# A change to a kernel

A Trainium2 kernel in raw Bass. Each change is traced through the code before it is run; then its result is given, and at the end why.

## The inputs

From the reference program:

~~~python
kernel_name = 'mk_vit_tower_cls_d1_tok_img1024_r4_d450f7'
~~~

The reference program's inputs, by name, type and shape:

~~~text
x: float32 [128, 3, 224, 224]
cls_tok: float32 [1, 1, 256]
L0_tok_W: float32 [256, 768]
L0_tok_b: float32 [256]
L0_attn_W_DQ: float32 [128, 16]
L0_attn_W_UQ: float32 [16, 128]
L0_attn_W_DKV: float32 [256, 16]
L0_attn_W_UKV: float32 [32, 256]
L0_attn_W_QR: float32 [64, 16]
L0_attn_W_KR: float32 [64, 16]
L0_attn_W_O: float32 [16, 16]
L0_attn_q_norm_w: float32 [16]
L0_attn_k_norm_w: float32 [16]
L0_ffn_cn_w1: float32 [256, 256]
L0_ffn_cn_b1: float32 [256]
L0_ffn_cn_w2: float32 [256, 128]
L0_ffn_cn_b2: float32 [128]
L0_ffn_cn_w3: float32 [128, 64]
L0_ffn_cn_b3: float32 [64]
L0_ffn_cn_w4: float32 [64, 1]
L0_ffn_cn_b4: float32 [1]
L0_ffn_gc_w1: float32 [256, 128]
L0_ffn_gc_b1: float32 [128]
L0_ffn_gc_w2: float32 [128, 64]
L0_ffn_gc_b2: float32 [64]
L0_ffn_gc_w3: float32 [64, 1]
L0_ffn_gc_b3: float32 [1]
L0_ffn_adaptive_range: float32 [1]
~~~

## The kernel

This version passes the check below. Parts that the changes do not touch are left out, as marked.

~~~python
from contextlib import ExitStack
import concourse.bass as bass
# ... lines 3 to 8 stand in the diff
P = 128
D = 256
FT = D // P
H = 16
HD = D // H
SLOT = 32
HG = H // 4
LN_EPS = 1e-5
RMS_EPS = 1.1920929e-07
NEG = -1e30
CYCLES = 3
Q, K, V, R = range(4)
def build(nc, a, out):
    B, _, KT, NP = a["x"].shape
    T = NP + 1
    TS = [P, T - P]
    T1 = TS[1]
# ... lines 26 to 29 left out
    N2 = 2 * T
    h1_dram = nc.dram_tensor("h1_scratch", (B, T, D), F32, kind="Internal").ap()
    ctx = ExitStack()
    with ctx:
        def sb(name, shape, dt=F32):
            return ctx.enter_context(nc.sbuf_tensor(name, shape, dt))
        def sem(name):
            return ctx.enter_context(nc.semaphore(name))
        ps = ctx.enter_context(nc.psum_tensor("ps", [P, 8, 512], F32))
        w_tok = sb("w_tok", [P, KT, D])
        tok_add = sb("tok_add", [P, 2, D])
        w_qkv = sb("w_qkv", [P, 4, 8, HD])
        wk_row = sb("wk_row", [P, HD])
        wq_col = sb("wq_col", [P, 1])
# ... lines 44 to 50 stand in the diff
        wdkv = sb("wdkv", [P, 2, HD])
        wukvT = sb("wukvT", [P, 2, 2 * HD])
        wqr = sb("wqr", [NR, HD])
# ... lines 54 to 57 left out
        cn_w1 = sb("cn_w1", [P, FT, F1])
# ... lines 59 to 74 left out
        sign = sb("sign", [P, 1])
        c_tf = sb("c_tf", [P, 1])
        c_gf = sb("c_gf", [P, 1])
# ... lines 78 to 83 stand in the diff
        rstd = sb("rstd", [P, 2, 1])
        hn = sb("hn", [P, 2, D])
        hnT = sb("hnT", [P, FT, T])
# ... lines 87 to 96 stand in the diff
        ctxT = sb("ctxT", [P, HG, T])
        rden = sb("rden", [P, 2, H])
        att = sb("att", [P, 2, D])
        hl = sb("hl", [P, 2, 2, 2, D])
        hk = sb("hk", [P, 2, 2, 2, D])
# ... lines 102 to 105 left out
        hn2 = sb("hn2", [P, 2, 4, D])
        X = sb("X", [P, 2, FT, N2])
        gsum = sb("gsum", [P, 2, FT, 2])
# ... lines 109 to 112 left out
        a1 = sb("a1", [P, 2, F1 // P, N2])
        a2 = sb("a2", [F2, 2, N2])
        a3 = sb("a3", [F3, 2, N2])
        th = sb("th", [P, 2, N2])
        cs = sb("cs", [P, 2, N2])
# ... lines 118 to 123 stand in the diff
        s_cv = sem("dve_constants")
        s_pw = sem("weight_products_ready")
        s_pwc = sem("weight_products_copied")
        x_loaded = [sem("x_loaded0"), sem("x_loaded1")]
        h1_stored = [sem("h1_stored0"), sem("h1_stored1")]
        tok_done = sem("tok_done")
        h_ready = sem("h_ready")
# ... lines 131 to 133 left out
        rstd_done = sem("rstd_done")
        hn_ready = sem("hn_ready")
        hnT_done = sem("hnT_transposed")
        hnT_ready = sem("hnT_ready")
        qkv_done = sem("qkv_done")
# ... lines 139 to 145 stand in the diff
        k_ready = sem("k_ready")
        qk_transposed = sem("qk_transposed")
        qT_ready = sem("qT_ready")
        kT_ready = sem("kT_ready")
        s_done = sem("scores_done")
        s_max = sem("scores_max")
        mx_transposed = sem("mx_transposed")
        mx_added = sem("mx_added")
# ... lines 154 to 157 left out
        ctx0_ready = sem("ctx0_ready")
        ctx1_ready = sem("ctx1_ready")
        ctx_transposed = sem("ctx_transposed")
        rden_done = sem("rden_done")
        att_ready = sem("att_ready")
        h1_ready = sem("h1_ready")
# ... lines 164 to 195 left out
            (gc_b3[:, 0:1], a["gc_b3"].partition_broadcast(P)),
            (ar[:], a["ar"].partition_broadcast(P)),
        ]
# ... lines 199 to 211 stand in the diff
        def _(sp):
            for dst, src in small_w:
                sp.dma_start(dst, src).then_inc(s_w, 16)
            sp.wait_ge(s_cv, 2)
            for dst, src in small_q:
                sp.dma_start(dst, src).then_inc(s_w, 16)
            sp.wait_ge(s_w, N_W - 16)
            sp.dma_start(tok_add[0:1, 0, :], a["cls"]).then_inc(s_w, 16)
            def load_x(m, par):
# ... lines 221 to 229 stand in the diff
            for n in range(8):
                sp.dma_start(w_qkv[HD * n:HD * n + HD, :, n, :], small[:, :, :]).then_inc(s_blk, 16)
            with sp.Fori(0, B // 2 - 1) as i:
                for par in range(2):
                    sp.wait_ge(tok_done, i * 4 + 2 * par + 2)
                    load_x(i * 2 + 2 + par, par)
                    store_h1(i * 2 + par, par)
            store_h1(B - 2, 0)
            store_h1(B - 1, 1)
            for par in range(2):
                sp.wait_ge(h1_stored[par], 16 * B)
            def load2(dst, i, c, s):
                for t in range(2):
                    src = h1_dram[:, t * P:t * P + TS[t], :].rearrange("(g n) p d -> g p n d", n=2)
                    sp.dma_start(dst[0:TS[t], c, t, :, :], src[i * 2 + c]).then_inc(s[c], 16)
# ... lines 245 to 252 left out
            if B > 4:
                with sp.Fori(0, B // 4 - 1) as i:
                    for c in range(2):
                        sp.wait_ge(hn2_ready[c], i * 4 + 4)
                        load2(hl, i + 1, c, hl_loaded)
                    for c in range(2):
                        store_out(i, c)
                        sp.wait_ge(out_stored[c], i * 32 + 32)
                        load2(hk, i + 1, c, hk_loaded)
            for c in range(2):
                store_out(B // 4 - 1, c)
            for c in range(2):
                sp.wait_ge(out_stored[c], 32 * (B // 4))
        @block.gpsimd
        def _(pool):
            g = nc.gpsimd
            g.memset(ident[:], 0.0).then_inc(s_cp, 1)
            g.memset(mask0[:], 0.0).then_inc(s_cp, 1)
# ... lines 271 to 283 stand in the diff
                pool.wait_ge(semaphore, value).then_inc(pool_waits, 1)
            def norm(m, t):
                M = TS[t]
                n = m * 2 + t + 1
                wait(mv_ready, n)
# ... lines 289 to 314 stand in the diff
                pool.wait_ge(qk_normed, n)
                k = qkv[:M, par, t, K, :, 0:HD]
                wk = wk_row[:M, :].rearrange("p (o d) -> p o d", o=1).to_broadcast([M, H, HD])
                g.tensor_tensor(k, k, wk, ALU.mult).then_inc(kw_done, 1)
                pool.wait_ge(kw_done, n)
                g.tensor_tensor(k, k, qkv[:M, par, t, R, :, 0:HD], ALU.add).then_inc(k_ready, 1)
            def select(m, i):
                wait(e_done, m * 12 + 3 * i + 2)
                v = p0[:, i, :, 0:P]
                g.affine_select(out=v, in_=v, compare_op=ALU.is_ge, fill=0.0, base=0,
                                pattern=[[0, HG], [1, P]], channel_multiplier=-1).then_inc(m_done, 1)
                wait(e_done, m * 12 + 3 * i + 3)
                v = p1[:T1, i, :, :]
                g.affine_select(out=v, in_=v, compare_op=ALU.is_ge, fill=0.0, base=0,
                                pattern=[[0, HG], [1, T1]], channel_multiplier=-1).then_inc(m_done, 1)
            def residual(m, par):
# ... lines 331 to 363 stand in the diff
                    wait(mv2_ready[c], i * 4 + 2 * t + 2)
                    g.tensor_scalar(ve2[:M, c, 2 * t:2 * t + 2], mv2[:M, c, 2 * t:2 * t + 2, 1], LN_EPS, None,
                                    ALU.add).then_inc(ve2_done[c], 1)
                    pool.wait_ge(ve2_done[c], i * 2 + t + 1)
                    g.tensor_tensor(rstd2[:M, c, 2 * t:2 * t + 2], ve2[:M, c, 2 * t:2 * t + 2],
                                    power[:M, 0:2], ALU.pow).then_inc(rstd2_done[c], 1)
                    wait(rstd2_done[c], i * 2 + t + 1)
# ... lines 371 to 391 left out
        def _(act):
            s = nc.scalar
            def copy(o, i_):
                return s.activation(o, i_, ACT.Copy)
            def exps(m, i):
                for jj in range(2):
                    act.wait_ge(t_done, m * 12 + 3 * i + jj + 1)
                    s.activation(p0[:, i, 2 * jj:2 * jj + 2, :],
                                 ps[:, TT[jj], 0:N2].rearrange("p (a b) -> p a b", b=T),
                                 ACT.Exp).then_inc(e_done, 1)
# ... lines 402 to 446 stand in the diff
                    copy(X[:, c, f, :], ps[:, 4 * c + f, 0:N2]).then_inc(x_ready[c], 1)
            def gnet(i, c):
                act.wait_ge(g_done[c], i * 3 + 1)
                s.activation(ga1[:, c, :], ps[:G1, 4 * c + 3, 0:2], ACT.Gelu, bias=gc_b1[:, 0:1],
                             scale=1.0 / T).then_inc(g_ready[c], 1)
                act.wait_ge(g_done[c], i * 3 + 2)
                s.activation(ga2[:, c, :], ps[:G2, 4 * c + 3, 0:2], ACT.Gelu, bias=gc_b2[:, 0:1])\
# ... lines 454 to 457 left out
            def layer(i, c, cyc, l):
                n = (i * CYCLES + cyc) * 5
                if l == 0:
                    for mt in range(2):
                        act.wait_ge(l_done[c], n + mt + 1)
                        s.activation(a1[:, c, mt, :], ps[:, 4 * c + mt, 0:N2], ACT.Gelu,
                                     bias=cn_b1[:, mt:mt + 1]).then_inc(l_ready[c], 1)
# ... lines 465 to 486 left out
        def _(dve):
            v = nc.vector
            v.memset(w_qkv[:], 0.0).then_inc(s_cv, 1)
            v.memset(wq_col[:], 0.0).then_inc(s_cv, 1)
# ... lines 491 to 502 stand in the diff
            v.tensor_scalar(cn_b4[:, 1:2], cn_b4[:, 0:1], 0.5, None, ALU.mult)
            v.tensor_scalar(gc_b3[:, 1:2], gc_b3[:, 0:1], 0.5, None, ALU.mult)
            v.tensor_scalar(c_tf[:], sign[:], ar[:, 0:1], 0.3, ALU.mult, ALU.mult).then_inc(s_cv, 1)
            v.tensor_scalar(c_gf[:], sign[:], ar[:, 0:1], 0.7, ALU.mult, ALU.mult).then_inc(s_cv, 1)
            v.tensor_scalar(c_base[:], sign[:], 0.1, None, ALU.mult).then_inc(s_cv, 1)
            dve.wait_ge(s_pw, 4)
            v.tensor_copy(small[:, Q, :], ps[:HD, 0, 0:HD]).then_inc(s_pwc, 1)
            v.tensor_copy(small[:, K, :], ps[:HD, 1, 0:HD]).then_inc(s_pwc, 1)
            v.tensor_copy(a_v[:], ps[:HD, 2, 0:HD]).then_inc(s_pwc, 1)
            v.tensor_copy(small[:, R, :], ps[:HD, 3, 0:HD]).then_inc(s_pwc, 1)
            dve.wait_ge(s_pw, 5)
            v.tensor_copy(small[:, V, :], ps[:HD, 4, 0:HD]).then_inc(s_pwc, 1)
# ... lines 515 to 521 stand in the diff
                n = m * 2 + t + 1
                dve.wait_ge(h_ready, n)
# ... lines 524 to 538 stand in the diff
                M = TS[t]
                dve.wait_ge(rs_ready, m * 2 + t + 1)
                qk = qkv[:M, par, t, Q:K + 1, :, 0:HD]
                r = rs[:M, t, :].rearrange("p (s h o) -> p s h o", s=2, o=1).to_broadcast([M, 2, H, HD])
                v.tensor_tensor(qk, qk, r, ALU.mult).then_inc(qk_normed, 1)
            def ctx0(m):
# ... lines 545 to 559 stand in the diff
                    if later(m, 1):
                        dve.wait_ge(h1_ready, m * 2 + t - 1)
# ... lines 562 to 601 stand in the diff
                    dve.wait_ge(hl_loaded[c], i * 32 + 32)
                    for n in range(2):
                        k = 2 * t + n
# ... lines 605 to 607 left out
            def gsums(i, c):
                dve.wait_ge(x_ready[c], i * 2 + 2)
                v.tensor_reduce(gsum[:, c, :, :], X[:, c, :, :].rearrange("p f (n t) -> p (f n) t", t=T), AX.X,
                                ALU.add).then_inc(gsum_ready[c], 1)
# ... lines 612 to 650 left out
        def _(pe):
            t_ = nc.tensor
            pe.wait_ge(s_w, N_W)
            t_.matmul(ps[:HD, 0, 0:HD], wdq[:], wuqT[:], start=True, stop=True).then_inc(s_pw, 1)
            for c in range(2):
                mm = t_.matmul(ps[:HD, 1, 0:HD], wdkv[:, c, :], wukvT[:, c, 0:HD], start=c == 0, stop=c == 1)
            mm.then_inc(s_pw, 1)
            for c in range(2):
                mm = t_.matmul(ps[:HD, 2, 0:HD], wukvT[:, c, HD:2 * HD], wdkv[:, c, :], start=c == 0, stop=c == 1)
            mm.then_inc(s_pw, 1)
# ... lines 661 to 700 stand in the diff
                for jj in range(2):
                    if again:
# ... lines 703 to 715 stand in the diff
                if jj == 0:
                    pe.wait_ge(m_done, m * 8 + 8)
                for j2 in range(2):
                    j = 2 * jj + j2
                    for i in range(4):
                        t_.matmul(ps[SLOT * i:SLOT * i + SLOT, W[1 - jj], j2 * T:j2 * T + T],
                                  qkv[:, par, 0, V, 4 * j + i, :], p0[:, i, j, :], start=True, stop=False,
                                  tile_position=(0, SLOT * i))
                    for i in range(4):
                        mm = t_.matmul(ps[SLOT * i:SLOT * i + SLOT, W[1 - jj], j2 * T + P:j2 * T + T],
                                       qkv[:T1, par, 1, V, 4 * j + i, :], p1[:T1, i, j, :], start=False, stop=True,
# ... lines 727 to 827 stand in the diff
                        M = TS[t]
                        if f == 0:
                            pe.wait_ge(hn2_ready[c], i * 4 + 2 * t + 2)
                        for n in range(2):
                            mm = t_.transpose(ps[:, 4 * c + f, n * T + t * P:n * T + t * P + M],
                                              hn2[:M, c, 2 * t + n, f * P:f * P + P], ident[:M, :M])
                    mm.then_inc(x_done[c], 1)
            def gnet(i, c):
                b = 4 * c + 3
                pe.wait_ge(gsum_ready[c], i + 1)
                for f in range(FT):
                    mm = t_.matmul(ps[:G1, b, 0:2], gc_w1[:, f, :], gsum[:, c, f, :], start=f == 0, stop=f == FT - 1)
                mm.then_inc(g_done[c], 1)
                pe.wait_ge(g_ready[c], i * 3 + 1)
                t_.matmul(ps[:G2, b, 0:2], gc_w2[:], ga1[:, c, :], start=True, stop=True).then_inc(g_done[c], 1)
                pe.wait_ge(g_ready[c], i * 3 + 2)
                t_.matmul(ps[:, b, 0:2], gc_w3r[:], ga2[:, c, :], start=True, stop=True).then_inc(g_done[c], 1)
            def layer(i, c, cyc, l):
                n = (i * CYCLES + cyc) * 5
                if l == 0:
                    for mt in range(2):
# ... lines 849 to 853 left out
                        for f in range(FT):
                            mm = t_.matmul(ps[:, 4 * c + mt, 0:N2], cn_w1[:, f, mt * P:mt * P + P], X[:, c, f, :],
# ... lines 856 to 900 left out
def kernel(**inputs):
# ... lines 902 to 907 left out
    B, C, Hh, Ww = x.shape
    S = 16
    gh, gw = Hh // S, Ww // S
    KT = C * S * S // P
# ... lines 912 to 939 left out
~~~

## The check

Each version is built for the chip and then run in the instruction-level simulator with its race detector on. The run must end, and the outputs must be finite and agree with the reference within bounds. A version can fail by a data race, a semaphore race, a deadlock, NaN or inf, wrong values, a read of memory that it has not written, or a refusal by the build. The simulator fills memory that was never written with NaN and refuses most reads of bytes that still belong to an earlier tile. The race detector takes semaphore waits and drains, with what follows from them, as order. Queue order serves between TensorE's matmuls and transposes, except in the row-tile case below; on another engine it does not order a compute instruction's write after an earlier compute instruction's read, whatever the distance. It also counts as data races, when nothing orders them, two engines on one PSUM bank and 32-partition quadrant, reads included; two matmuls from different row tiles of one tiling mode into one bank and quadrant; and two Pool instructions in which different Q7 cores both read or both write the same 16 partitions, the cores being counted from each operand's start partition. A wait on an engine's compute instruction covers its earlier compute instructions. Most reads of SBUF or PSUM bytes last written under another tensor's name are refused, padding included.

## Change 1, to the kernel above

~~~diff
--- before.py
+++ after.py
@@ -3,6 +3,7 @@
 from concourse import mybir
 F32 = mybir.dt.float32
 BF16 = mybir.dt.bfloat16
+F32R = mybir.dt.float32r
 ALU = mybir.AluOpType
 ACT = mybir.ActivationFunctionType
 AX = mybir.AxisListType
@@ -44,7 +45,8 @@
         ident = sb("ident", [P, P])
         ident_b = sb("ident_b", [P, P], BF16)
         mask0 = sb("mask0", [P, 4, P], BF16)
-        mask1 = sb("mask1", [P, 2, T], BF16)
+        mask1 = sb("mask1", [P, 2, T1 + 1], BF16)
+        rms_eps = sb("rms_eps", [P, 1])
         power = sb("power", [P, 2 * H])
         wdq = sb("wdq", [DL, HD])
         wuqT = sb("wuqT", [DL, HD])
@@ -78,6 +80,7 @@
         c_base = sb("c_base", [P, 1])
         xb = sb("xb", [P, 2, KT, T])
         h = sb("h", [P, 2, 2, D])
+        h1 = sb("h1", [P, 2, 2, D])
         st = sb("st", [P, 2, 6])
         mv = sb("mv", [P, 2, 2])
         ve = sb("ve", [P, 2, 1])
@@ -87,10 +90,12 @@
         qkv = sb("qkv", [P, 2, 2, 4, H, SLOT])
         sq = sb("sq", [P, 2, 2, H, HD])
         ss = sb("ss", [P, 2, 2 * H])
-        se = sb("se", [P, 2, 2 * H])
+        ls = sb("ls", [P, 2, 2 * H])
         rs = sb("rs", [P, 2, 2 * H])
-        qT = sb("qT", [P, 2, HG, T])
-        kT = sb("kT", [P, 2, HG, T])
+        qT = sb("qT", [P, HG, T])
+        kT = sb("kT", [P, HG, T])
+        qR = sb("qR", [P, HG, T + 1], F32R)
+        kR = sb("kR", [P, HG, T + 1], F32R)
         mx = sb("mx", [P, 2, H, SLOT])
         p0 = sb("p0", [P, 4, HG, T])
         p1 = sb("p1", [P, 4, HG, T1])
@@ -118,6 +123,8 @@
         u0 = sb("u0", [P, 2, N2])
         u1 = sb("u1", [P, 2, N2])
         SA, SB, TT, TK, W = 0, (1, 2), (3, 4), 5, (6, 7)
+        KB = (TK, W[1])
+        WQ = ((W[0], W[1]), (W[1], W[0]))
         s_w = sem("weights_loaded")
         s_blk = sem("qkv_blocks_loaded")
         s_cp = sem("pool_constants")
@@ -139,7 +146,7 @@
         qkv_ready = sem("qkv_ready")
         sq_ready = sem("sq_ready")
         ss_ready = sem("ss_ready")
-        se_done = sem("se_done")
+        ls_ready = sem("log_ready")
         rs_ready = sem("rs_ready")
         qk_normed = sem("qk_normed")
         kw_done = sem("kw_done")
@@ -199,13 +206,13 @@
         small_q = [(wq_col[SLOT * i:SLOT * i + HD, :], a["wq"].rearrange("(p o) -> p o", o=1))
                    for i in range(4)]
         N_W = 16 * (len(small_w) + len(small_q) + 1)
-        def images(eng, both, first, last):
-            first()
-            both(1, 1)
+        def images(eng, step):
+            step(0, 0, True, False)
+            step(1, 1, True, True)
             with eng.Fori(0, B // 2 - 1) as i:
-                both(i * 2 + 2, 0)
-                both(i * 2 + 3, 1)
-            last(B - 1, 1)
+                step(i * 2 + 2, 0, True, True)
+                step(i * 2 + 3, 1, True, True)
+            step(B, 0, False, True)
         def later(m, n):
             return not isinstance(m, int) or m >= n
         @block.sync
@@ -221,9 +228,9 @@
                 sp.dma_start(xb[:, par, :, 1:T], a["x"][m]).then_inc(x_loaded[par], 16)
             def store_h1(m, par):
                 sp.wait_ge(h1_ready, m * 2 + 1)
-                sp.dma_start(h1_dram[m, 0:P, :], h[:, par, 0, :]).then_inc(h1_stored[par], 16)
+                sp.dma_start(h1_dram[m, 0:P, :], h1[:, par, 0, :]).then_inc(h1_stored[par], 16)
                 sp.wait_ge(h1_ready, m * 2 + 2)
-                sp.dma_start(h1_dram[m, P:T, :], h[0:T1, par, 1, :]).then_inc(h1_stored[par], 16)
+                sp.dma_start(h1_dram[m, P:T, :], h1[0:T1, par, 1, :]).then_inc(h1_stored[par], 16)
             load_x(0, 0)
             load_x(1, 1)
             sp.wait_ge(s_pwc, 5)
@@ -271,13 +278,14 @@
             g.memset(mask1[:], 0.0).then_inc(s_cp, 1)
             g.memset(sign[:], 1.0).then_inc(s_cp, 1)
             g.memset(power[:], -0.5).then_inc(s_cp, 1)
-            pool.wait_ge(s_cp, 5)
+            g.memset(rms_eps[:], RMS_EPS).then_inc(s_cp, 1)
+            pool.wait_ge(s_cp, 6)
             g.affine_select(out=ident[:], in_=ident[:], compare_op=ALU.not_equal, fill=1.0, base=0,
                             pattern=[[-1, P]], channel_multiplier=1).then_inc(s_cp, 1)
             g.affine_select(out=mask0[:], in_=mask0[:], compare_op=ALU.is_ge, fill=NEG, base=0,
                             pattern=[[0, 4], [-1, P]], channel_multiplier=1).then_inc(s_cp, 1)
-            g.affine_select(out=mask1[:], in_=mask1[:], compare_op=ALU.is_ge, fill=NEG, base=P,
-                            pattern=[[0, 2], [-1, T]], channel_multiplier=1).then_inc(s_cp, 1)
+            g.affine_select(out=mask1[:], in_=mask1[:], compare_op=ALU.is_ge, fill=NEG, base=0,
+                            pattern=[[0, 2], [-1, T1 + 1]], channel_multiplier=1).then_inc(s_cp, 1)
             g.affine_select(out=sign[:], in_=sign[:], compare_op=ALU.is_ge, fill=-1.0, base=P // 2 - 1,
                             pattern=[[0, 1]], channel_multiplier=-1).then_inc(s_cp, 1)
             def wait(semaphore, value):
@@ -289,26 +297,6 @@
                 g.tensor_scalar(ve[:M, t, :], mv[:M, t, 1:2], LN_EPS, None, ALU.add).then_inc(ve_done, 1)
                 pool.wait_ge(ve_done, n)
                 g.tensor_tensor(rstd[:M, t, :], ve[:M, t, :], power[:M, 0:1], ALU.pow).then_inc(rstd_done, 1)
-            def norm_apply(m, par, t):
-                M = TS[t]
-                wait(rstd_done, m * 2 + t + 1)
-                g.tensor_scalar(hn[:M, t, :], h[:M, par, t, :], mv[:M, t, 0:1], rstd[:M, t, :],
-                                ALU.subtract, ALU.mult).then_inc(hn_ready, 1)
-            def squares(m, par, t):
-                M = TS[t]
-                pool.wait_ge(qkv_ready, m * 4 + 2 * t + 2)
-                if later(m, 1):
-                    pool.wait_ge(ss_ready, m * 2 - 1 + t)
-                g.tensor_tensor(sq[:M, t], qkv[:M, par, t, Q:K + 1, :, 0:HD], qkv[:M, par, t, Q:K + 1, :, 0:HD],
-                                ALU.mult).then_inc(sq_ready, 1)
-            def rms(m, t):
-                M = TS[t]
-                n = m * 2 + t + 1
-                wait(ss_ready, n)
-                g.tensor_scalar(se[:M, t, :], ss[:M, t, :], 1.0 / HD, RMS_EPS, ALU.mult, ALU.add)\
-                 .then_inc(se_done, 1)
-                pool.wait_ge(se_done, n)
-                g.tensor_tensor(rs[:M, t, :], se[:M, t, :], power[:M, :], ALU.pow).then_inc(rs_ready, 1)
             def k_sum(m, par, t):
                 M = TS[t]
                 n = m * 2 + t + 1
@@ -331,33 +319,28 @@
                 for t in range(2):
                     M = TS[t]
                     pool.wait_ge(att_ready, m * 2 + t + 1)
-                    g.tensor_tensor(h[:M, par, t, :], h[:M, par, t, :], att[:M, t, :], ALU.add)\
+                    if later(m, 2):
+                        pool.wait_ge(h1_stored[par], m * 16 - 16 * par)
+                    g.tensor_tensor(h1[:M, par, t, :], h[:M, par, t, :], att[:M, t, :], ALU.add)\
                      .then_inc(h1_ready, 1)
-            def stage(m, par, both=True):
-                for t in range(2):
-                    norm(m, t)
-                for t in range(2):
-                    norm_apply(m, par, t)
-                if both:
-                    select(m - 1, 0)
-                    select(m - 1, 1)
-                squares(m, par, 0)
-                rms(m, 0)
-                squares(m, par, 1)
-                k_sum(m, par, 0)
-                rms(m, 1)
-                if both:
-                    select(m - 1, 2)
-                k_sum(m, par, 1)
-                if both:
-                    select(m - 1, 3)
-                    residual(m - 1, 1 - par)
-            def last(m, par):
-                for i in range(4):
-                    select(m, i)
-                residual(m, par)
+            def step(n, par, new, old):
+                if new:
+                    norm(n, 0)
+                    norm(n, 1)
+                if old:
+                    select(n - 1, 0)
+                    select(n - 1, 1)
+                if new:
+                    k_sum(n, par, 0)
+                if old:
+                    select(n - 1, 2)
+                    select(n - 1, 3)
+                if new:
+                    k_sum(n, par, 1)
+                if old:
+                    residual(n - 1, 1 - par)
             pool.wait_ge(s_w, N_W)
-            images(pool, stage, lambda: stage(0, 0, False), last)
+            images(pool, step)
             def norm2(i, c):
                 for t in range(2):
                     M = TS[t]
@@ -402,45 +385,66 @@
                 act.wait_ge(t_done, m * 12 + 3 * i + 3)
                 s.activation(p1[:T1, i, :, :], ps[:T1, TK, 0:4 * T1].rearrange("p (a b) -> p a b", b=T1),
                              ACT.Exp).then_inc(e_done, 1)
-            def hnT_copy(m):
-                act.wait_ge(hnT_done, m + 1)
-                copy(hnT[:], ps[:, W[0], 0:N2].rearrange("p (f n) -> p f n", f=FT)).then_inc(hnT_ready, 1)
-            def qkv_copy(m, par, t):
-                M = TS[t]
-                for f in range(FT):
-                    act.wait_ge(qkv_done, m * 4 + 2 * t + f + 1)
-                    copy(qkv[:M, par, t, :, 8 * f:8 * f + 8, 0:HD],
-                         ps[:M, W[1 - f], :].rearrange("p (s h d) -> p s h d", s=4, d=HD)).then_inc(qkv_ready, 1)
-            def qT_copy(m, par):
+            def hnT_copy(m, t):
+                act.wait_ge(hnT_done, m * 2 + t + 1)
+                a, b = t * P, t * P + TS[t]
+                copy(hnT[:, :, a:b], ps[:, W[1 - t], 0:N2].rearrange("p (f n) -> p f n", f=FT)[:, :, a:b])\
+                    .then_inc(hnT_ready, 1)
+            def qkv_copy(m, par, t, f):
+                M = TS[t]
+                bank = ps[:M, WQ[t][f], :].rearrange("p (s h d) -> p s h d", s=4, d=HD)
+                act.wait_ge(qkv_done, m * 4 + 2 * t + f + 1)
+                s.activation(sq[:M, t, :, 8 * f:8 * f + 8, :], bank[:, Q:K + 1], ACT.Square).then_inc(sq_ready, 1)
+                copy(qkv[:M, par, t, :, 8 * f:8 * f + 8, 0:HD], bank).then_inc(qkv_ready, 1)
+            def rms(m, t):
+                M = TS[t]
+                n = m * 2 + t + 1
+                act.wait_ge(ss_ready, n)
+                s.activation(ls[:M, t, :], ss[:M, t, :], ACT.Ln, bias=rms_eps[:M, 0:1], scale=1.0 / HD)\
+                 .then_inc(ls_ready, 1)
+                act.wait_ge(ls_ready, n)
+                s.activation(rs[:M, t, :], ls[:M, t, :], ACT.Exp, scale=-0.5).then_inc(rs_ready, 1)
+            def qT_copy(m):
                 for jj in range(2):
                     act.wait_ge(qk_transposed, m * 4 + jj + 1)
-                    s.activation(qT[:, par, 2 * jj:2 * jj + 2, :],
-                                 ps[:, W[1 - jj], 0:N2].rearrange("p (a b) -> p a b", b=T),
-                                 ACT.Copy, scale=wq_col[:, 0:1]).then_inc(qT_ready, 1)
+                    v = ps[:, TT[jj], 0:N2].rearrange("p (a b) -> p a b", b=T)
+                    s.activation(qR[:, 2 * jj:2 * jj + 2, 0:T], v, ACT.Copy, scale=wq_col[:, 0:1])\
+                     .then_inc(qT_ready, 1)
+                    s.activation(qT[:, 2 * jj:2 * jj + 2, :], v, ACT.Copy, scale=wq_col[:, 0:1])\
+                     .then_inc(qT_ready, 1)
             def ctx1(m):
                 act.wait_ge(pv_done, m * 2 + 2)
                 copy(ctxT[:, 2:4, :], ps[:, W[0], 0:N2].rearrange("p (a b) -> p a b", b=T))\
                     .then_inc(ctx1_ready, 1)
-            def stage(m, par, both=True):
-                if both:
-                    exps(m - 1, 0)
-                hnT_copy(m)
-                if both:
-                    exps(m - 1, 1)
-                qkv_copy(m, par, 0)
-                if both:
-                    exps(m - 1, 2)
-                qkv_copy(m, par, 1)
-                if both:
-                    exps(m - 1, 3)
-                    ctx1(m - 1)
-                qT_copy(m, par)
-            def last(m, par):
-                for i in range(4):
-                    exps(m, i)
-                ctx1(m)
-            act.wait_ge(s_cv, 11)
-            images(act, stage, lambda: stage(0, 0, False), last)
+            def step(n, par, new, old):
+                if old:
+                    qT_copy(n - 1)
+                if new:
+                    hnT_copy(n, 0)
+                    qkv_copy(n, par, 0, 0)
+                if old:
+                    exps(n - 1, 0)
+                if new:
+                    qkv_copy(n, par, 0, 1)
+                if old:
+                    exps(n - 1, 1)
+                if new:
+                    rms(n, 0)
+                    hnT_copy(n, 1)
+                    qkv_copy(n, par, 1, 0)
+                if old:
+                    exps(n - 1, 2)
+                if new:
+                    qkv_copy(n, par, 1, 1)
+                if old:
+                    exps(n - 1, 3)
+                if new:
+                    rms(n, 1)
+                if old:
+                    ctx1(n - 1)
+            act.wait_ge(s_cv, 12)
+            act.wait_ge(s_cp, 10)
+            images(act, step)
             def x_copy(i, c):
                 for f in range(FT):
                     act.wait_ge(x_done[c], i * 2 + f + 1)
@@ -491,12 +495,13 @@
             v.memset(mx[:], 0.0).then_inc(s_cv, 1)
             v.memset(qkv[:], 0.0).then_inc(s_cv, 1)
             v.memset(xb[:, :, :, 0:1], 0.0).then_inc(s_cv, 1)
+            v.memset(kR[:, :, T:T + 1].bitcast(F32), 0.0).then_inc(s_cv, 1)
             dve.wait_ge(s_cv, 4)
             v.memset(qkv[:, :, :, K:V + 1, :, HD:HD + 1].rearrange("p a t s h o -> p (a t) (s h) o"), 1.0)\
              .then_inc(s_cv, 1)
             dve.wait_ge(s_w, N_W)
             v.tensor_scalar(wq_col[:], wq_col[:], float(HD) ** -0.5, None, ALU.mult).then_inc(s_cv, 1)
-            dve.wait_ge(s_cp, 9)
+            dve.wait_ge(s_cp, 10)
             v.tensor_copy(ident_b[:], ident[:]).then_inc(s_cv, 1)
             v.tensor_copy(cn_w4r[:], cn_w4[:, 0:1].to_broadcast([F3, P]))
             v.tensor_copy(gc_w3r[:], gc_w3[:, 0:1].to_broadcast([G2, P]))
@@ -515,7 +520,7 @@
             def embed(m, par, t):
                 M = TS[t]
                 dve.wait_ge(tok_done, m * 2 + t + 1)
-                v.tensor_tensor(h[:M, par, t, :], ps[:M, W[t], 0:D], tok_add[:M, t, :], ALU.add)\
+                v.tensor_tensor(h[:M, par, t, :], ps[:M, W[0], 0:D], tok_add[:M, t, :], ALU.add)\
                  .then_inc(h_ready, 1)
             def stats(m, par, t):
                 M = TS[t]
@@ -524,15 +529,20 @@
                 v.bn_stats(st[:M, t, :], h[:M, par, t, :]).then_inc(bn_done, 1)
                 dve.wait_ge(bn_done, n).then_inc(dve_waits, 1)
                 v.bn_aggr(mv[:M, t, :], st[:M, t, :]).then_inc(mv_ready, 1)
-            def add_max(m, par):
+            def hn_apply(m, par, t):
+                M = TS[t]
+                dve.wait_ge(rstd_done, m * 2 + t + 1)
+                v.tensor_scalar(hn[:M, t, :], h[:M, par, t, :], mv[:M, t, 0:1], rstd[:M, t, :],
+                                ALU.subtract, ALU.mult).then_inc(hn_ready, 1)
+            def add_max(m):
                 for jj in range(2):
                     dve.wait_ge(mx_transposed, m * 2 + jj + 1)
-                    q = qT[:, par, 2 * jj:2 * jj + 2, :]
-                    v.tensor_tensor(q, q, ps[:, W[1 - jj], 0:N2].rearrange("p (a b) -> p a b", b=T), ALU.add)\
+                    q = qT[:, 2 * jj:2 * jj + 2, :]
+                    v.tensor_tensor(q, q, ps[:, TT[jj], 0:N2].rearrange("p (a b) -> p a b", b=T), ALU.add)\
                      .then_inc(mx_added, 1)
             def rms_sum(m, t):
                 M = TS[t]
-                dve.wait_ge(sq_ready, m * 2 + t + 1)
+                dve.wait_ge(sq_ready, m * 4 + 2 * t + 2)
                 v.tensor_reduce(ss[:M, t, :], sq[:M, t].rearrange("p s h d -> p (s h) d"), AX.X, ALU.add)\
                  .then_inc(ss_ready, 1)
             def rms_mul(m, par, t):
@@ -545,15 +555,16 @@
                 dve.wait_ge(pv_done, m * 2 + 1)
                 v.tensor_copy(ctxT[:, 0:2, :], ps[:, W[1], 0:N2].rearrange("p (a b) -> p a b", b=T))\
                  .then_inc(ctx0_ready, 1)
-            def kT_copy(m, par):
+            def kT_copy(m):
                 for jj in range(2):
                     dve.wait_ge(qk_transposed, m * 4 + 3 + jj)
-                    v.tensor_copy(kT[:, par, 2 * jj:2 * jj + 2, :],
-                                  ps[:, W[1 - jj], 0:N2].rearrange("p (a b) -> p a b", b=T)).then_inc(kT_ready, 1)
+                    src = ps[:, KB[jj], 0:N2].rearrange("p (a b) -> p a b", b=T)
+                    v.tensor_copy(kR[:, 2 * jj:2 * jj + 2, 0:T], src).then_inc(kT_ready, 1)
+                    v.tensor_copy(kT[:, 2 * jj:2 * jj + 2, :], src).then_inc(kT_ready, 1)
             def attend(m):
                 for t in range(2):
                     M = TS[t]
-                    c = ps[:M, W[1 - t], :].rearrange("p (h d) -> p h d", d=SLOT)
+                    c = ps[:M, TT[t], :].rearrange("p (h d) -> p h d", d=SLOT)
                     dve.wait_ge(ctx_transposed, m * 2 + t + 1)
                     v.reciprocal(rden[:M, t, :], c[:, :, HD]).then_inc(rden_done, 1)
                     dve.wait_ge(rden_done, m * 2 + t + 1)
@@ -562,40 +573,42 @@
                     r = rden[:M, t, :].rearrange("p (h o) -> p h o", o=1).to_broadcast([M, H, HD])
                     v.tensor_tensor(att[:M, t, :].rearrange("p (h d) -> p h d", d=HD), c[:, :, 0:HD], r,
                                     ALU.mult).then_inc(att_ready, 1)
-            def maxima(m):
-                for i in range(4):
-                    n = m * 12 + 3 * i
-                    dve.wait_ge(s_done, n + 1)
-                    v.tensor_reduce(mx[:, 0, i:H:4, HD], ps[:, SA, :].rearrange("p (a b) -> p a b", b=P),
+            def maxima(m, i):
+                n = m * 12 + 3 * i
+                dve.wait_ge(s_done, n + 1)
+                v.tensor_reduce(mx[:, 0, i:H:4, HD], ps[:, SA, :].rearrange("p (a b) -> p a b", b=P),
+                                AX.X, ALU.max, negate=True).then_inc(s_max, 1)
+                for jj in range(2):
+                    dve.wait_ge(s_done, n + 2 + jj)
+                    v.tensor_reduce(mx[:T1, 1, i + 8 * jj:i + 8 * jj + 5:4, HD],
+                                    ps[:T1, SB[jj], 0:2 * (T + 1)].rearrange("p (a b) -> p a b", b=T + 1),
                                     AX.X, ALU.max, negate=True).then_inc(s_max, 1)
-                    for jj in range(2):
-                        dve.wait_ge(s_done, n + 2 + jj)
-                        v.tensor_reduce(mx[:T1, 1, i + 8 * jj:i + 8 * jj + 5:4, HD],
-                                        ps[:T1, SB[jj], 0:N2].rearrange("p (a b) -> p a b", b=T),
-                                        AX.X, ALU.max, negate=True).then_inc(s_max, 1)
-            def stage(m, par, both=True):
-                if later(m, 2):
-                    dve.wait_ge(h1_stored[par], m * 16 - 16 * par)
-                embed(m, par, 0)
-                if both:
-                    add_max(m - 1, 1 - par)
-                stats(m, par, 0)
-                embed(m, par, 1)
-                stats(m, par, 1)
-                for t in range(2):
-                    rms_sum(m, t)
-                    rms_mul(m, par, t)
-                if both:
-                    ctx0(m - 1)
-                kT_copy(m, par)
-                if both:
-                    attend(m - 1)
-                maxima(m)
-            def last(m, par):
-                add_max(m, par)
-                ctx0(m)
-                attend(m)
-            images(dve, stage, lambda: stage(0, 0, False), last)
+            def step(n, par, new, old):
+                if new:
+                    embed(n, par, 0)
+                    stats(n, par, 0)
+                if old:
+                    kT_copy(n - 1)
+                if new:
+                    hn_apply(n, par, 0)
+                if old:
+                    for i in range(3):
+                        maxima(n - 1, i)
+                if new:
+                    embed(n, par, 1)
+                    stats(n, par, 1)
+                if old:
+                    maxima(n - 1, 3)
+                    add_max(n - 1)
+                if new:
+                    hn_apply(n, par, 1)
+                    for t in range(2):
+                        rms_sum(n, t)
+                        rms_mul(n, par, t)
+                if old:
+                    ctx0(n - 1)
+                    attend(n - 1)
+            images(dve, step)
             def stats2(i, c):
                 for t in range(2):
                     M = TS[t]
@@ -661,40 +674,38 @@
             t_.matmul(ps[:HD, 3, 0:HD], wkr[:], wqr[:], start=True, stop=True).then_inc(s_pw, 1)
             pe.wait_ge(s_pwc, 3)
             t_.matmul(ps[:HD, 4, 0:HD], a_v[:], woT[:], start=True, stop=True).then_inc(s_pw, 1)
-            pe.wait_ge(s_cv, 11)
+            pe.wait_ge(s_cv, 12)
             pe.wait_ge(s_pwc, 5)
-            pe.wait_ge(s_cp, 9)
+            pe.wait_ge(s_cp, 10)
             def bank(b, n, width):
                 return ps[:, b, 0:n * width].rearrange("p (a b) -> p a b", b=width)
-            def tok(m, par, t):
-                M = TS[t]
-                for k in range(KT):
-                    mm = t_.matmul(ps[:M, W[t], 0:D], xb[:, par, k, t * P:t * P + M], w_tok[:, k, :],
+            def tok(m, par, t, ks=None):
+                M = TS[t]
+                for k in range(KT) if ks is None else ks:
+                    mm = t_.matmul(ps[:M, W[0], 0:D], xb[:, par, k, t * P:t * P + M], w_tok[:, k, :],
                                    start=k == 0, stop=k == KT - 1)
-                mm.then_inc(tok_done, 1)
+                if ks is None or KT - 1 in ks:
+                    mm.then_inc(tok_done, 1)
             def mxT(m, jj):
                 for j2 in range(2):
                     j = 2 * jj + j2
                     for t in range(2):
                         M = TS[t]
-                        mm = t_.transpose(ps[:, W[1 - jj], j2 * T + t * P:j2 * T + t * P + M],
+                        mm = t_.transpose(ps[:, TT[jj], j2 * T + t * P:j2 * T + t * P + M],
                                           mx[:M, t, 4 * j:4 * j + 4, :].rearrange("p h d -> p (h d)"), ident[:M, :M])
                 mm.then_inc(mx_transposed, 1)
-            def hn_transpose(m):
-                for t in range(2):
-                    M = TS[t]
-                    pe.wait_ge(hn_ready, m * 2 + t + 1)
-                    for f in range(FT):
-                        mm = t_.transpose(ps[:, W[0], f * T + t * P:f * T + t * P + M],
-                                          hn[:M, t, f * P:f * P + P], ident[:M, :M])
+            def hn_transpose(m, t):
+                M = TS[t]
+                pe.wait_ge(hn_ready, m * 2 + t + 1)
+                for f in range(FT):
+                    mm = t_.transpose(ps[:, W[1 - t], f * T + t * P:f * T + t * P + M],
+                                      hn[:M, t, f * P:f * P + P], ident[:M, :M])
                 mm.then_inc(hnT_done, 1)
-            def project(m, t):
-                M = TS[t]
-                for f in range(FT):
-                    t_.matmul(ps[:M, W[1 - f], :], hnT[:, f, t * P:t * P + M],
-                              w_qkv[:].rearrange("p s h d -> p (s h d)"), start=True, stop=True)\
-                      .then_inc(qkv_done, 1)
-            def scoresT(m, par, i):
+            def project(m, t, f):
+                M = TS[t]
+                t_.matmul(ps[:M, WQ[t][f], :], hnT[:, f, t * P:t * P + M],
+                          w_qkv[:].rearrange("p s h d -> p (s h d)"), start=True, stop=True).then_inc(qkv_done, 1)
+            def scoresT(m, i):
                 rows = slice(SLOT * i, SLOT * i + SLOT)
                 n = m * 12 + 3 * i
                 again = i > 0 or later(m, 1)
@@ -703,13 +714,13 @@
                         pe.wait_ge(e_done, n - 2 + jj)
                     for j2 in range(2):
                         j = 2 * jj + j2
-                        mm = t_.matmul(ps[:, TT[jj], j2 * T:j2 * T + T], kT[rows, par, j, 0:P], qT[rows, par, j, :],
+                        mm = t_.matmul(ps[:, TT[jj], j2 * T:j2 * T + T], kT[rows, j, 0:P], qT[rows, j, :],
                                        start=True, stop=True)
                     mm.then_inc(t_done, 1)
                 if again:
                     pe.wait_ge(e_done, n)
                 for j in range(4):
-                    mm = t_.matmul(ps[:T1, TK, j * T1:j * T1 + T1], kT[rows, par, j, P:T], qT[rows, par, j, P:T],
+                    mm = t_.matmul(ps[:T1, TK, j * T1:j * T1 + T1], kT[rows, j, P:T], qT[rows, j, P:T],
                                    start=True, stop=True)
                 mm.then_inc(t_done, 1)
             def pv(m, par, jj):
@@ -727,101 +738,102 @@
                                        tile_position=(0, SLOT * i))
                 mm.then_inc(pv_done, 1)
             def qk_transpose(m, par, slot, jj):
+                bank = TT[jj] if slot == Q else KB[jj]
                 for j2 in range(2):
                     j = 2 * jj + j2
                     for t in range(2):
                         M = TS[t]
-                        mm = t_.transpose(ps[:, W[1 - jj], j2 * T + t * P:j2 * T + t * P + M],
+                        mm = t_.transpose(ps[:, bank, j2 * T + t * P:j2 * T + t * P + M],
                                           qkv[:M, par, t, slot, 4 * j:4 * j + 4, :], ident[:M, :M])
                 mm.then_inc(qk_transposed, 1)
             def ctx_transpose(m, t):
                 M = TS[t]
                 for j in range(4):
-                    mm = t_.transpose(ps[:M, W[1 - t], j * P:j * P + P], ctxT[:, j, t * P:t * P + M], ident[:, :])
+                    mm = t_.transpose(ps[:M, TT[t], j * P:j * P + P], ctxT[:, j, t * P:t * P + M], ident[:, :])
                 mm.then_inc(ctx_transposed, 1)
-            def scores(m, par):
+            def scores(m, i):
+                rows = slice(SLOT * i, SLOT * i + SLOT)
+                n = m * 12 + 3 * i
+                again = i > 0 or later(m, 1)
+                if again:
+                    pe.wait_ge(s_max, n - 2)
+                for j in range(4):
+                    t_.matmul(ps[:, SA, j * P:j * P + P], qR[rows, j, 0:P], kR[rows, j, 0:P],
+                              start=j == 0, stop=False)
+                t_.matmul(ps[:, SA, :], ident_b[:], mask0[:].rearrange("p a b -> p (a b)"), start=False, stop=True)\
+                  .then_inc(s_done, 1)
+                for jj in range(2):
+                    if again:
+                        pe.wait_ge(s_max, n - 1 + jj)
+                    bank = ps[:T1, SB[jj], 0:2 * (T + 1)].rearrange("p (a b) -> p a b", b=T + 1)
+                    for j2 in range(2):
+                        t_.matmul(bank[:, j2, :], qR[rows, 2 * jj + j2, P:T], kR[rows, 2 * jj + j2, :],
+                                  start=j2 == 0, stop=False)
+                    t_.matmul(bank[:, :, P:T + 1], ident_b[:T1, :T1], mask1[:T1], start=False, stop=True)\
+                      .then_inc(s_done, 1)
+            def step(n, par, new, old):
+                o, opar = n - 1, 1 - par
+                if new:
+                    pe.wait_ge(x_loaded[par], n * 8 + 16 - 8 * par)
+                    tok(n, par, 0)
+                if old:
+                    if later(o, 1):
+                        pe.wait_ge(att_ready, o * 2)
+                    pe.wait_ge(qk_normed, o * 2 + 2)
+                    qk_transpose(o, opar, Q, 0)
+                    qk_transpose(o, opar, Q, 1)
+                    pe.wait_ge(k_ready, o * 2 + 2)
+                    qk_transpose(o, opar, K, 0)
+                    qk_transpose(o, opar, K, 1)
+                    pe.wait_ge(qT_ready, o * 4 + 4)
+                    pe.wait_ge(kT_ready, o * 4 + 4)
+                if new:
+                    pe.wait_ge(h_ready, n * 2 + 1)
                 for i in range(4):
-                    rows = slice(SLOT * i, SLOT * i + SLOT)
-                    G3 = m * 12 + 3 * i
-                    if i > 0 or later(m, 1):
-                        pe.wait_ge(s_max, G3 - 2)
-                    t_.matmul(ps[:, SA, :], ident_b[:], mask0[:].rearrange("p a b -> p (a b)"), start=True, stop=False)
-                    for j in range(4):
-                        mm = t_.matmul(ps[:, SA, j * P:j * P + P], qT[rows, par, j, 0:P], kT[rows, par, j, 0:P],
-                                       start=False, stop=j == 3)
-                    mm.then_inc(s_done, 1)
-                    for jj in range(2):
-                        if i > 0 or later(m, 1):
-                            pe.wait_ge(s_max, G3 - 1 + jj)
-                        t_.matmul(ps[:T1, SB[jj], 0:N2], ident_b[:T1, :T1],
-                                  mask1[:T1].rearrange("p a b -> p (a b)"), start=True, stop=False)
-                        for j2 in range(2):
-                            mm = t_.matmul(ps[:T1, SB[jj], j2 * T:j2 * T + T], qT[rows, par, 2 * jj + j2, P:T],
-                                           kT[rows, par, 2 * jj + j2, :], start=False, stop=j2 == 1)
-                        mm.then_inc(s_done, 1)
-            def after_pv(m):
-                pe.wait_ge(ctx0_ready, m + 1)
-                pe.wait_ge(ctx1_ready, m + 1)
-            def stage(m, par, both=True):
-                o, opar = m - 1, 1 - par
-                pe.wait_ge(x_loaded[par], m * 8 + 16 - 8 * par)
-                if both and later(m, 2):
-                    pe.wait_ge(att_ready, o * 2)
-                tok(m, par, 0)
-                if both:
+                    if old:
+                        scores(o, i)
+                    if new and i < 3:
+                        tok(n, par, 1, range(i * KT // 3, (i + 1) * KT // 3))
+                if new:
+                    hn_transpose(n, 0)
+                if old:
                     pe.wait_ge(s_max, o * 12 + 12)
                     mxT(o, 0)
-                    pe.wait_ge(h_ready, m * 2 + 1)
                     mxT(o, 1)
-                    pe.wait_ge(mx_added, o * 2 + 1)
-                tok(m, par, 1)
-                if both:
+                if new:
+                    if not old:
+                        pe.wait_ge(s_blk, 128)
+                    pe.wait_ge(h_ready, n * 2 + 2)
+                    pe.wait_ge(hnT_ready, n * 2 + 1)
+                    project(n, 0, 0)
+                if old:
                     pe.wait_ge(mx_added, o * 2 + 2)
-                    scoresT(o, opar, 0)
-                hn_transpose(m)
-                if both:
-                    scoresT(o, opar, 1)
-                if not both:
-                    pe.wait_ge(s_blk, 128)
-                pe.wait_ge(h_ready, m * 2 + 2)
-                pe.wait_ge(hnT_ready, m + 1)
-                project(m, 0)
-                if both:
-                    scoresT(o, opar, 2)
-                pe.wait_ge(qkv_ready, m * 4 + 2)
-                project(m, 1)
-                if both:
-                    scoresT(o, opar, 3)
-                    pe.wait_ge(qkv_ready, m * 4 + 4)
+                    scoresT(o, 0)
+                if new:
+                    project(n, 0, 1)
+                if old:
+                    scoresT(o, 1)
+                if new:
+                    pe.wait_ge(qkv_ready, n * 4 + 1)
+                    hn_transpose(n, 1)
+                    pe.wait_ge(hnT_ready, n * 2 + 2)
+                    pe.wait_ge(qkv_ready, n * 4 + 2)
+                    project(n, 1, 0)
+                if old:
+                    scoresT(o, 2)
+                if new:
+                    project(n, 1, 1)
+                if old:
+                    scoresT(o, 3)
+                    if new:
+                        pe.wait_ge(qkv_ready, n * 4 + 4)
                     pv(o, opar, 0)
                     pv(o, opar, 1)
-                    after_pv(o)
-                pe.wait_ge(qk_normed, m * 2 + 2)
-                qk_transpose(m, par, Q, 0)
-                qk_transpose(m, par, Q, 1)
-                pe.wait_ge(k_ready, m * 2 + 2)
-                for jj in range(2):
-                    pe.wait_ge(qT_ready, m * 2 + jj + 1)
-                    qk_transpose(m, par, K, jj)
-                for t in range(2):
-                    pe.wait_ge(kT_ready, m * 2 + t + 1)
-                    if both:
-                        ctx_transpose(o, t)
-                scores(m, par)
-            def last(m, par):
-                pe.wait_ge(att_ready, m * 2)
-                pe.wait_ge(s_max, m * 12 + 12)
-                mxT(m, 0)
-                mxT(m, 1)
-                pe.wait_ge(mx_added, m * 2 + 2)
-                for i in range(4):
-                    scoresT(m, par, i)
-                pv(m, par, 0)
-                pv(m, par, 1)
-                after_pv(m)
-                for t in range(2):
-                    ctx_transpose(m, t)
-            images(pe, stage, lambda: stage(0, 0, False), last)
+                    pe.wait_ge(ctx0_ready, o + 1)
+                    pe.wait_ge(ctx1_ready, o + 1)
+                    ctx_transpose(o, 0)
+                    ctx_transpose(o, 1)
+            images(pe, step)
             def x_transpose(i, c):
                 for f in range(FT):
                     for t in range(2):
~~~

### Trace

1. Hunks in order, no judgement.
 - Adds `F32R`; `mask1` becomes `[P, 2, T1 + 1]`; adds `rms_eps`, `h1`, `ls` (for `se`), `qR`, `kR`. `qT` and `kT` lose their parity axis.
 - Adds `KB = (TK, W[1])` = banks 5, 7 and `WQ = ((6, 7), (7, 6))`.
 - Semaphore `se_done` becomes `ls_ready`. `images` now calls `step(n, par, new, old)`.
 - SP stores `h1` instead of `h`.
 - Pool: one more memset, a new `mask1` select, `norm_apply`, `squares` and `rms` removed, `residual` writes `h1`, new order.
 - ACT: `hnT_copy` per t, `Square` from PSUM, `rms` by Ln and Exp, `qT_copy` writes `qR` and `qT`, new order.
 - DVE: memset of the `kR` pad, constant counts up by one, `hn_apply`, `kT_copy` twice, `attend` from TT banks, `maxima` per i.
 - PE: `tok` always into `W[0]` = bank 6, `mxT` and `ctx_transpose` in TT = banks 3, 4, projections in `WQ`, scores in F32R with the mask last, new order and waits.

2. Constant counts. Pool does six memsets and four selects, so `s_cp` ends at 10, and DVE, ACT and PE wait for 10. DVE does memsets of w_qkv, wq_col, mx, qkv, xb and kR (6), ones (7), wq_col scale (8), ident_b (9), then three constants (12). Waits of 12 match. `dve.wait_ge(s_cv, 4)` covers the fourth memset, `qkv`, which is the one rewritten. All agree.

3. Are the new operands covered? `kR[:, :, T:T+1]` is zeroed before `s_cv` 12, which PE awaits. Columns 0 to T-1 are written by `kT_copy` and `kT_ready` is awaited to `o*4+4`, two increments for each of two jj. `qR` column T is never read: the slices are `0:P` and `P:T`. `rms_eps` comes under `s_cp`, awaited by ACT. The Trainium skill does not say what rules a builder puts on the shapes of float32r matmul operands, apart from the forced column group; nothing printed contradicts the shapes.

4. Score accumulation. In bank SA, `start=j == 0` clears the bits of the whole bank, j 1 to 3 overwrite, and the ident_b matmul then adds to all 512 columns. In SB, j2=0 clears bits on the quadrants of T1, j2=1 overwrites, and the mask adds on `P:T + 1`. This fits the PSUM page of the Trainium skill: a matmul without the first flag overwrites where the bit is clear. The mask keeps p - c >= 0; pad column c = T1 exceeds every p < T1, so it gets NEG. Columns below P are earlier keys than every query of the second tile. Numerically sound. The shift by an approximate max cancels in the softmax, since `scoresT` uses the full-precision tensors.

5. Step 0 by hand on PE: `step(0, 0, True, False)`.
 - Wait `x_loaded[0]` >= 16, `tok(0,0,0)` to bank 6. Wait `h_ready` 1. `tok` for t=1 in three parts to bank 6.
 - `hn_transpose(0, 0)` to `W[1]` = 7. Wait `s_blk`, `h_ready` 2, `hnT_ready` 1. `project(0,0,0)` to bank 6, whose last reader, embed t=1, is behind `h_ready` 2.
 - `project(0,0,1)` to bank 7, whose reader `hnT_copy` is behind `hnT_ready` 1.
 - Wait `qkv_ready` 1, `hn_transpose(0, 1)` to `W[0]` = 6. Wait `hnT_ready` 2 and `qkv_ready` 2, `project(0,1,0)` to `WQ[1][0]` = 7.
 - `project(0,1,1)` to `WQ[1][1]` = 6; the hnT read of 6 is behind `hnT_ready` 2.
 The final block opens with `if old:` and is skipped, and with it the `pe.wait_ge(qkv_ready, n * 4 + 4)` nested there under `if new:`.

6. Step 1 on PE, `step(1, 1, True, True)`, begins with `pe.wait_ge(x_loaded[par], n * 8 + 16 - 8 * par)`: 8+16-8 = 16 on `x_loaded[1]`. That load is issued by SP up front, through `load_x(1, 1)`. It says nothing of ACT. Next comes `tok(n, par, 0)`, whose matmuls write `ps[:M, W[0], 0:D]`, bank 6, partitions 0 to 127, columns 0 to 255.

7. Who still reads bank 6? ACT in step 0 runs `qkv_copy(0, 0, 1, 1)`: it waits `qkv_done` >= 0+2+1+1 = 4, then Square and Copy read `ps[:M, WQ[1][1], :]`, bank 6, partitions 0 to T1-1. Its release is `qkv_ready` 4. Does PE hold anything at 4 or later before step 1's tok? Its largest `qkv_ready` wait so far is 2. Later evidence, `qk_normed` >= 2, depends on rms_sum and thus on the squares, but it stands after the tok. So nothing orders the read before the write.

8. Timing makes it real as well. PE issues the tok matmuls directly after `project(0,1,1)`, while ACT must first see `qkv_done` 4, having also `qkv_copy(0,0,1,0)` to finish. The engines are independent, and the PSUM page states that a TensorE write and a ScalarE read in one bank and quadrant collide. The race detector counts it as well.

9. Does a steady step have it? With `old` true, `qkv_ready` n*4+4 is awaited before `pv`, and `ctx1_ready` covers ACT's later read of bank 6 before the next tok. So only the passage from step 0 to step 1 is open, and every run takes it.

10. Remaining places, briefly. TT in `qk_transpose` Q is behind `att_ready` o*2; mxT's TT after `qT_ready` 4(o+1); scoresT's TT after `mx_added`. Bank 5 as KB[0] follows the earlier exps through pv's `m_done` wait, since the Pool select waits on `e_done`. `h1[par]` is reused behind `h1_stored`: m=2 gives 32, two stores of 16, and m=3 gives 48-16 = 32.

11. Is there an earlier deadlock? DVE does `hn_apply(1,1,0)` before the maxima, and PE's scores need `s_max` of only the previous i. `exps(0,0)` on ACT needs scoresT(0,0), which needs `add_max`, ahead of `hn_apply` t=1 on DVE. SP's `store_h1(0)` needs only step 1's residual. No cycle.

12. Weighing: SBUF grows by about 4 KiB for `h1`, with qR and kR roughly offset by the halved qT and kT; the full total cannot be formed. A build objection to float32r is possible but unsupported. The unordered pair on bank 6, PE's `tok(1, 1, 0)` against ACT's `qkv_copy(0, 0, 1, 1)`, is present on every schedule, so the forecast is a data race.

Verdict before the run: it fails with a data race (chance of passing: 6 in 100).

### Result

The version failed with a data race.

~~~text
PsumBankConflict: PSUM bank conflict (core 0): Activation READ(ps) and the earlier PE WRITE(ps) both use PSUM bank 6, partitions 0-31, and nothing orders them: the earlier instruction is PE instruction #29 and engine Activation is only synchronized with PE instructions through #27.
Prior Instruction I-1682 :  PE Matmult out=[dt.float32@ps_set+3072:[[4096, 128], [1, 256]]] in=[dt.float32@w_tok_set+256:[[1536, 128], [1, 256]], dt.float32@xb_set+1379:[[2364, 128], [1, 128]]] start_tensor_calc=False stop_tensor_calc=False tile_size=(128, 128) tile_position=(0, 0) 
Current Instruction I-620 : ACT Activation wait:S[qkv_done]>=4 out=[dt.float32@sq_set+640:[[1024, 69], [256, 2], [1, 128]]] in=[dt.float32@ps_set+3072:[[4096, 69], [1, 256]], 0, 1, 0] func=ActivationFunctionType.Square  update:S[sq_ready]++1
~~~

## Trying a fix

Step 7 found it: PE #29 is `tok(1, 1, 0)` at k=1 (`xb` 1379 = 1182 + 197), ACT's Square is `qkv_copy(0, 0, 1, 1)` (`sq` 640, `qkv_done` 4), bank 6. The dropped DVE `h1_stored` wait likewise exposes `h` between `residual(n-2)` and `embed(n, par, 0)`.

~~~diff
--- before.py
+++ after.py
@@ -586,4 +586,6 @@
             def step(n, par, new, old):
                 if new:
+                    if later(n, 2):
+                        dve.wait_ge(h1_ready, n * 2 - 2)
                     embed(n, par, 0)
                     stats(n, par, 0)
@@ -826,6 +828,7 @@
                 if old:
                     scoresT(o, 3)
-                    if new:
-                        pe.wait_ge(qkv_ready, n * 4 + 4)
+                if new:
+                    pe.wait_ge(qkv_ready, n * 4 + 4)
+                if old:
                     pv(o, opar, 0)
                     pv(o, opar, 1)
~~~

PE now ends step 0 behind `qkv_ready` 4, so both bank 6 reads precede the next `tok`. DVE waits for 2n-2 `h1_ready` increments, exactly the residuals through image n-2, before reusing `h`; Pool needs nothing DVE issues after that wait, so no cycle forms. No space is added. The remaining risk is a second fault that the stopped run hid, such as another reused buffer. Chance of passing: 82 in 100.

The patched version passed the check.

The run confirms that both hunks together pass; the patched version was not run on a chip. The second hunk, on PE, cures the bank 6 race by holding PE at the end of step 0; a wait in front of `tok(n, par, 0)` would also serve. The `h1_ready` hunk was not tested alone, so its need rests on the code and not on a run. Its `n * 2 - 2` also awaits the t = 1 residual, where `n * 2 - 3` would do for t = 0.

## Why change 1 failed

The check counts two engines on one PSUM bank and quadrant as a data race, and the PSUM page of the Trainium skill states the hazard: a TensorE write and a ScalarE read there collide. An overlap on a chip would raise an error and spoil data; not run.

In the passing kernel, PE in stage 0 took the `qk_normed` and `kT_ready` waits before its scores and the next `tok`, and these followed all four qkv copies.

The trace in hindsight. The forecast was right. Steps 5 to 7 decided it, and they hold: the skipped wait, `x_loaded[1]` >= 16, and bank 6 with an open reader.

Step 12's doubt about float32r is settled for the check, since the patched version passed. The trace omitted one thing: the removed `dve.wait_ge(h1_stored[par], m * 16 - 16 * par)` also kept `embed` off `h` while Pool's `residual` of two images earlier read it. For t = 0 no printed wait of the failing version replaces it. For t = 1 the `rstd_done` wait in `hn_apply(n, par, 0)` does, because Pool issues `norm(n, 0)` after that residual. The patched version supplies the t = 0 order; no run showed that race by itself.

To carry over. When a pipeline is reordered so that a step's first matmul reuses a bank, trace the hand-over from the prologue step, where waits nested under the "old" branch are skipped, to the first full step. Find the wait that covers the bank's last reader. When a wait is removed, list every buffer that it protected.
